# A change to a kernel

A Trainium2 kernel in Tile. Each change is traced through the code before it is run; then its result is given, and at the end why.

## The inputs

From the reference program:

~~~python
kernel_name = 'mk_gnn_resnorm_d1_gnn_r16_466f2a'
~~~

The reference program's inputs, by name, type and shape:

~~~text
x: float32 [3125, 128]
src: int32 [100000]
dst: int32 [100000]
edge_type_5: int32 [100000]
L0_gnn_W_Q: float32 [5, 8, 128, 16]
L0_gnn_W_K: float32 [5, 8, 128, 16]
L0_gnn_W_V: float32 [5, 8, 128, 16]
L0_gnn_attn_bias: float32 [5, 8]
L0_gnn_out_proj_w: float32 [128, 128]
L0_gnn_out_proj_b: float32 [128]
L0_gnn_ln_gamma: float32 [128]
L0_gnn_ln_beta: float32 [128]
~~~

## The kernel

This version passes the check below. Parts that the changes do not touch are left out, as marked.

~~~python
from contextlib import ExitStack
import concourse.bass as bass
import concourse.tile as tile
from concourse import mybir
from concourse._compat import with_exitstack
from concourse.masks import make_identity
F32 = mybir.dt.float32
BF16 = mybir.dt.bfloat16
I32 = mybir.dt.int32
AF = mybir.ActivationFunctionType
ALU = mybir.AluOpType
AX = mybir.AxisListType
PSUM = bass.MemoryType.PSUM
DRAM = bass.MemoryType.DRAM
P = 128
N = 3125
NT = 25
NP = NT * P
R = 5
HEADS = 8
HD = 16
H = 128
E = 100000
C = 782
EP = P * C
NROW = R * NP
QW = H + HEADS
KVW = 2 * H
SW = H + 2 * HEADS
J = 34
NG = C // J
LN_EPS = 1e-5
BIG = 1e30
NEG4 = -4e9
GE = 512
T = GE // P
NGR = -(-E // GE)
HG = 99
HR = NGR - HG
GP = NGR * GE
WN = 25
WR = WN * R
CATCH_UP = ()
RH = 3
D = 64
LW = HEADS + 1
PW = H + HEADS
FAR = 4000
AHEAD = 2
LAG = 8
LAG_H = 7
HALVED = 0
SR = 250
NSR = E // SR
SB = P * E // N // SR
SPAD = 5
QB = 3
KVB = 22
HELD = 21
KVA = 9
@with_exitstack
def gnn_kernel(
    ctx: ExitStack,
# ... lines 64 to 77 left out
):
    nc = tc.nc
    flag = ctx.enter_context(tc.tile_pool(name="flag", bufs=1))
    n_bad_i = flag.tile([1, 1], I32, name="n_bad_i")
# ... lines 82 to 91 left out
def slack(n):
    n = min(n, N)
    e = E * n / N
    return int(5.0 * max(e * (1 - e / E), 0.0) ** 0.5) + 16 if 0 < n < N else 0
def full_at(n, more=0):
    last = E // N * n + slack(n) + more
    return -(-min(E, last) // GE) - 1 if n < N else NGR - 1
def block_of(g, ends=tuple(P * (b + 1) for b in range(NT))):
    return min(
        b for b, n in enumerate(ends)
        if n >= N or E // N * n - slack(n) >= min(E, (g + 1) * GE)
    )
NF = NT - 1 - HALVED
MB = [(P * b, P * (b + 1), None) for b in range(NF)]
for b in range(NF, NT):
    MB += [(n, min(n + P // 2, N), b) for n in range(P * b, min(P * (b + 1), N), P // 2)]
MEND = tuple(n for _, n, _ in MB)
NM = len(MB)
def windowed_path(
    tc, n_bad_i, x, src, dst, edge_type, w_q, w_k, w_v, attn_bias, out_w, out_b, gamma, beta, out
):
    nc = tc.nc
    ctx = ExitStack()
    const = ctx.enter_context(tc.tile_pool(name="const", bufs=1))
    dram = ctx.enter_context(tc.tile_pool(name="dram", bufs=1, space=DRAM))
    kv_d = dram.tile([((NT - 1) * P + 64) * R, KVW], F32, name="kv_d")
    q_d = dram.tile([NP * R, 3 * H], BF16, name="q_d")
    m_d = dram.tile([NP * R, 3 * HEADS], BF16, name="m_d")
    lg_d = dram.tile([GP, LW], F32, name="lg_d")
    key_d = dram.tile([NGR, GE], BF16, name="key_d")
    def keep(name, shape, dt=F32):
        return const.tile(shape, dt, name=name)
# ... lines 124 to 141 left out
    def buffers(those):
        for i in those:
            kvs_[i] = ctx.enter_context(tc.tile_pool(name=f"kvp{i}", bufs=1)).tile(
                [P, T, KVW], F32, name=f"kv{i}"
            )
    at_once = range(KVA)
    buffers(at_once)
    ahead = ctx.enter_context(tc.tile_pool(name="ahead", bufs=3))
    pre = ExitStack()
    load = pre.enter_context(tc.tile_pool(name="load", bufs=1))
    pps = pre.enter_context(tc.tile_pool(name="pps", bufs=1, space=PSUM))
    work = pre.enter_context(tc.tile_pool(name="work", bufs=2))
    full = (NT - 1) * P
    xn = load.tile([P, NT, H], F32, name="xn")
    nc.vector.memset(xn[:, NT - 1, :], 0.0)
    nc.sync.dma_start(xn[:, :4, :], x[: 4 * P].rearrange("(i p) h -> p i h", p=P))
    fr = load.tile([1, NGR + NSR], I32, name="fr")
# ... lines 159 to 169 left out
    wn = load.tile([3 * R * HEADS, H * HD], F32, name="wn")
# ... lines 171 to 179 left out
    lr = load.tile([1, NGR], I32, name="lr")
# ... lines 181 to 186 left out
    base = load.tile([HG, 2], I32, name="base")
    ident = keep("ident", [P, P])
    make_identity(nc, ident)
    def iota(name, pattern, n, base=0, mult=0, dt=F32, pool=const):
        t = pool.tile([P, n], dt, name=name)
        nc.gpsimd.iota(
            t, pattern=pattern, base=base, channel_multiplier=mult,
            allow_small_or_imprecise_dtypes=True,
        )
        return t
    node = iota("node", [[P, NT]], NT, mult=1)
    row_of = iota("row_of", [[0, 1]], 1, mult=1)
    row_at = iota("row_at", [[1, P]], P)
    step = iota("step", [[1, P]], P, mult=-1, pool=load)
    slot = iota("slot", [[1, D]], D)
# ... lines 202 to 212 left out
    nextp = load.tile([P, P], F32, name="nextp")
    nc.vector.tensor_scalar(nextp, step, -1.0, None, op0=ALU.is_equal)
    wrap = load.tile([P, P], F32, name="wrap")
# ... lines 216 to 221 left out
    off = load.tile([1, NT], F32, name="off")
    cap = load.tile([P, NM], F32, name="cap")
# ... lines 224 to 227 left out
    off_h = load.tile([P, NT], F32, name="off_h")
    for b in range(NF, NT - 1):
        nc.gpsimd.memset(off_h[:, b : b + 1], float(slack(P * b + P // 2)))
    warm = load.tile([1, 1], F32, name="warm")
    nc.scalar.copy(warm, eps_t[0:1, :])
    for n in range(8):
        busy = pps.tile([P, 4, P], F32, name="busy", tag="pr", bufs=4)
# ... lines 235 to 239 left out
    for d0 in range(0, HD, 4):
        wp = pps.tile([P, 4, 3, R, HEADS], F32, name="wp", tag="wp", bufs=2)
        for d in range(4):
# ... lines 243 to 245 left out
            )
        copy = nc.vector.tensor_copy if d0 % 8 == 0 else nc.scalar.copy
        for s, to in enumerate((kv_to[:, 0], kv_to[:, 1], q_to)):
            copy(to[:, :, :, d0 : d0 + 4], wp[:, :, s].rearrange("h d r k -> h r k d"))
    def load_rows(name, a, pad):
        t = load.tile([HG, 2, GE], I32, name=name)
        nc.vector.memset(t[:, 1, :], pad)
        nc.scalar.dma_start(t[:, 0, :], a[: HG * GE].rearrange("(g i) -> g i", i=GE))
        nc.scalar.dma_start(
            t[: HR - 1, 1, :], a[HG * GE : (NGR - 1) * GE].rearrange("(g i) -> g i", i=GE)
        )
        rest = E - (NGR - 1) * GE
        nc.scalar.dma_start(
            t[HR - 1 : HR, 1, :rest], a[(NGR - 1) * GE :].rearrange("(g i) -> g i", g=1)
        )
        return t
    dst_r = load_rows("dst_r", dst, FAR)
    typ_r = load_rows("typ_r", edge_type, 0)
    src_r = load_rows("src_r", src, 0)
    firsts = load.tile([P, (NT + 2) * SB], F32, name="firsts")
    nc.vector.memset(firsts[:, :SPAD], -1.0)
    nc.vector.memset(firsts[:, SPAD + NSR :], float(FAR))
    frf = load.tile([1, NGR + NSR], F32, name="frf")
    def begins():
        nc.vector.tensor_copy(frf, fr)
        fp = pps.tile([P, NSR], F32, name="fp", tag="tr", bufs=2)
        nc.tensor.matmul(fp, ones[0:1, :], frf[:, NGR:], start=True, stop=True)
        nc.vector.tensor_copy(firsts[:, SPAD : SPAD + NSR], fp)
    nodes = load.tile([1, NGR - 1], F32, name="nodes")
    def windows_a():
        nc.vector.tensor_copy(first, frf[:, :NGR])
        nc.vector.tensor_scalar_mul(first5, frf[:, :NGR], float(R))
        nc.vector.tensor_tensor(
            nodes, frf[:, 1:NGR], frf[:, : NGR - 1], op=ALU.subtract
        )
    def windows_b():
        fp = pps.tile([P, NGR - 1], F32, name="fp", tag="tr", bufs=2)
        nc.tensor.matmul(fp, ones[0:1, :], nodes, start=True, stop=True)
        shift = load.tile([P, NGR - 1], F32, name="shift")
        nc.vector.tensor_scalar(shift, fp, float(R), row_of, op0=ALU.mult, op1=ALU.subtract)
        nc.vector.tensor_tensor(
            carried[:, 1:, :], shift[:, :, None].to_broadcast([P, NGR - 1, R]),
            less_r[:, None, :].to_broadcast([P, NGR - 1, R]), op=ALU.is_equal,
        )
    grp = load.tile([P, NT], F32, name="grp")
    grp_i = load.tile([P, NT], I32, name="grp_i")
    nodeh = load.tile([P, NT], F32, name="nodeh")
    nc.vector.tensor_scalar_add(nodeh, node, -0.5)
    into = load.tile([P, NT], F32, name="into")
    live = {}
    def window(g, table, engine):
        return nc.values_load(
            table[0:1, g : g + 1],
            engines=[engine],
            min_val=0,
            max_val=(N - 1) * (R if table is first5 else 1),
            skip_runtime_bounds_check_because="destinations are nodes",
        )
    SPE, ACTE = mybir.EngineType.SP, mybir.EngineType.Activation
    def fetch_keys(g):
        kt = ahead.tile([P, T, P], BF16, name="kt")
        nc.sync.dma_start(kt.rearrange("w t p -> w (t p)"), key_d[g].partition_broadcast(P))
        live["kt", g] = kt
    def fetch_q(g):
        qw = ahead.tile([P, 3, H], BF16, name="qw")
        f = window(g, first5, SPE)
        nc.sync.dma_start(qw.rearrange("w s h -> w (s h)"), q_d[bass.ds(f, P), :])
        live["qw", g] = qw
    kept = {}
    def turn(b):
        tp = pps.tile([P, P], F32, name="tp", tag="tr", bufs=2)
        nc.tensor.transpose(tp, xn[:, b, :], ident)
        if b < QB:
            kept[b] = xT = load.tile([P, P], F32, name=f"xT{b}")
        else:
            xT = work.tile([P, P], F32, name="xT", bufs=4)
        nc.vector.tensor_copy(xT, tp)
        return xT
    def table(b, xT):
        n_ = P if b < NT - 1 else 64
        kvs = work.tile([P, R * 2, H], F32, name="kvs", bufs=3)
        wf = wkv.rearrange("h r s c -> h (r s) c")
        for n, (c0, c1) in enumerate(((0, 4), (4, 8), (8, 10))):
            pr = pps.tile([P, 4, H], F32, name="pr", tag="pr", bufs=4)
# ... lines 330 to 332 left out
            if n != 1:
                nc.scalar.copy(kvs[:, c0:c1, :], pr[:, : c1 - c0, :])
            else:
                nc.vector.tensor_copy(kvs[:, c0:c1, :], pr[:, : c1 - c0, :])
        nc.sync.dma_start(
# ... lines 338 to 340 left out
    def rows_of():
        less = load.tile([P, NT, 3, SB], F32, name="less")
        rows = firsts.rearrange("p (b s) -> p b s", s=SB)
        for i in range(3):
            nc.vector.tensor_tensor(
                less[:, :, i, :], rows[:, i : i + NT, :],
                node[:, :, None].to_broadcast([P, NT, SB]), op=ALU.is_lt,
            )
        nc.vector.tensor_reduce(grp, less.rearrange("p b i s -> p b (i s)"), AX.X, ALU.add)
        nc.vector.tensor_tensor(grp, grp, row0, op=ALU.add)
        nc.vector.tensor_scalar(grp, grp, 0.0, None, op0=ALU.max)
        nc.vector.tensor_copy(grp_i, grp)
    def in_row(b):
        dr = work.tile([P, SR], I32, name="dr", bufs=8)
        nc.gpsimd.indirect_dma_start(
            out=dr, out_offset=None, in_=dst.rearrange("(g i) -> g i", i=SR),
            in_offset=bass.IndirectOffsetOnAxis(ap=grp_i[:, b : b + 1], axis=0),
        )
        return dr
    def count(b, dr):
        sign = work.tile([P, SR], F32, name="sign")
        nc.scalar.activation(
            sign, dr, AF.Sign, bias=nodeh[:, b : b + 1], scale=-1.0,
            accum_out=into[:, b : b + 1],
        )
    kvrow = load.tile([HG, 2, GE], F32, name="kvrow")
    keyr = load.tile([HG, 2, GE], F32, name="keyr")
    typr = load.tile([HG, 2, GE], F32, name="typr")
    def keys_a():
        nc.vector.tensor_copy(base, dst_r[:, :, 0])
        basef = load.tile([HG, 2], F32, name="basef")
        nc.vector.tensor_copy(basef, base)
        for s in range(2):
            nc.vector.tensor_scalar(
                keyr[:, s, :], dst_r[:, s, :], basef[:, s : s + 1], float(R),
                op0=ALU.subtract, op1=ALU.mult,
            )
    def keys_b():
        nc.vector.tensor_tensor(keyr, keyr, typ_r, op=ALU.add)
        keyb = load.tile([HG, 2, T, P], BF16, name="keyb")
        nc.vector.tensor_copy(keyb, keyr.rearrange("g s (p t) -> g s t p", t=T))
        nc.scalar.dma_start(key_d[:HG, :], keyb[:, 0].rearrange("g t p -> g (t p)"))
        for p0, p1 in ((0, HR - 1), (HR - 1, HR)):
            nc.scalar.dma_start(
                key_d[HG + p0 : HG + p1, :], keyb[p0:p1, 1].rearrange("g t p -> g (t p)")
            )
    def keys_c():
        nc.vector.scalar_tensor_tensor(
            kvrow.rearrange("g s i -> g (s i)"), src_r.rearrange("g s i -> g (s i)"), float(R),
            typ_r.rearrange("g s i -> g (s i)"), op0=ALU.mult, op1=ALU.add,
        )
        nc.scalar.activation(typr, typ_r, AF.Identity, bias=1.0)
    def along(a, s, put):
        ep = pps.tile([P, T, HG], F32, name="ep", tag="wp", bufs=2)
        for t in range(T):
            nc.tensor.transpose(ep[:, t, :], a[:, s, t::T], ident[:HG, :HG])
        n = HR if s else HG
        put(ep[:, :, :n], slice(s * HG, s * HG + n))
    def put_idx(ep, g):
        nc.vector.tensor_copy(idx[:, :, g], ep)
    def put_key(ep, g):
        nc.scalar.mul(nkey[:, :, g], ep, -1.0)
    def put_typ(ep, g):
        nc.scalar.copy(typ1[:, :, g], ep)
    def sorted_rows():
        srt = load.tile([HG, 2, GE], BF16, name="srt")
        nc.vector.tensor_tensor(
            srt[:, :, : GE - 1], dst_r[:, :, : GE - 1], dst_r[:, :, 1:], op=ALU.is_gt
        )
        nc.vector.tensor_reduce(vio[:HG, 0:1], srt[:, :, : GE - 1], AX.XY, ALU.add)
    def sorted_ends():
        lrf = load.tile([1, 2, NGR], F32, name="lrf")
        nc.vector.tensor_copy(lrf[:, 0, :], lr)
        nc.vector.tensor_tensor(lrf[:, 1, :], lrf[:, 0, :], frf[:, :NGR], op=ALU.subtract)
        nc.vector.tensor_scalar(
            lrf[:, 1, :], lrf[:, 1, :], float(WN - 1), None, op0=ALU.is_gt, op1=ALU.add,
            accum_out=vio[0:1, 1:2],
        )
        nc.vector.tensor_tensor(
            lrf[:, 1, : NGR - 1], lrf[:, 0, : NGR - 1], frf[:, 1:NGR], op=ALU.is_gt
        )
        nc.vector.tensor_reduce(vio[0:1, 2:3], lrf[:, 1, : NGR - 1], AX.X, ALU.add)
    begin = load.tile([P, NT + 1], F32, name="begin")
    degs = load.tile([P, NT], F32, name="degs")
    def starts():
        nc.vector.memset(begin[:, NT:], float(E))
        nc.vector.tensor_scalar(into, into, 0.5, SR / 2, op0=ALU.mult, op1=ALU.add)
        nc.vector.scalar_tensor_tensor(
            begin[:, :NT], grp, float(SR), into, op0=ALU.mult, op1=ALU.add
        )
        nc.vector.tensor_tensor(start_i[:, :NF], begin[:, :NF], cap[:, :NF], op=ALU.min)
        endp = pps.tile([P, NT], F32, name="endp", tag="tr", bufs=2)
        nc.tensor.matmul(endp, nextp, begin[:, :NT], start=True, stop=False)
        nc.tensor.matmul(endp, wrap, begin[:, 1:], start=False, stop=True)
        nc.vector.tensor_tensor(degs, endp, begin[:, :NT], op=ALU.subtract)
        nc.vector.tensor_copy(deg[:, :NF], degs[:, :NF])
    def halves():
        hp = pps.tile([P, 2, 2, NT - NF], F32, name="hp", tag="tr", bufs=2)
        for h in range(2):
            twice = load.tile([P, 2, P // 2], F32, name=f"twice{h}")
# ... lines 441 to 449 left out
        for i, to in enumerate((start_i, deg)):
            for h in range(2):
# ... lines 452 to 454 left out
                if i:
                    nc.vector.tensor_copy(to[:, NF + h :: 2], hp[:, i, h, :m])
                else:
                    nc.vector.tensor_tensor(
                        to[:, NF + h :: 2], hp[:, i, h, :m], cap[:, NF + h :: 2], op=ALU.min
                    )
    def checks():
        many = load.tile([P, NT], F32, name="many")
# ... lines 463 to 465 left out
        dev = load.tile([1, 2, NT], F32, name="dev")
        nc.vector.tensor_tensor(dev[:, 0, :], begin[0:1, :NT], mid[0:1, :], op=ALU.subtract)
        nc.vector.tensor_scalar_mul(dev[:, 1, :], dev[:, 0, :], -1.0)
        nc.vector.tensor_tensor(dev[:, 0, :], dev[:, 0, :], dev[:, 1, :], op=ALU.max)
        nc.vector.tensor_tensor(dev[:, 0, :], dev[:, 0, :], off, op=ALU.is_gt)
        if NF < NT - 1:
            half = slice(P // 2, P // 2 + 1)
            devh = load.tile([P, 2, NT - 1 - NF], F32, name="devh")
# ... lines 474 to 478 left out
            nc.vector.tensor_scalar_mul(dh[:, 1, :], dh[:, 0, :], -1.0)
            nc.vector.tensor_tensor(dh[:, 0, :], dh[:, 0, :], dh[:, 1, :], op=ALU.max)
            nc.vector.tensor_tensor(dh[:, 0, :], dh[:, 0, :], off_h[half, NF : NT - 1], op=ALU.is_gt)
            nc.vector.tensor_reduce(vio[half, 1:2], dh[:, 0, :], AX.X, ALU.add)
        dsum = load.tile([1, 1], F32, name="dsum")
        nc.vector.tensor_reduce(dsum, dev[:, 0, :], AX.X, ALU.add)
        nc.vector.tensor_tensor(vio[0:1, 2:3], vio[0:1, 2:3], dsum, op=ALU.add)
        vp = pps.tile([P, 4], F32, name="vp", tag="tr", bufs=2)
# ... lines 487 to 489 left out
    ow = load.tile([P, H], F32, name="ow")
    def small_loads():
        nc.scalar.dma_start(beta_t, beta.partition_broadcast(P))
        nc.scalar.dma_start(gamma_t, gamma.partition_broadcast(P))
        nc.scalar.dma_start(ow, out_w)
        nc.scalar.dma_start(bias4, attn_bias.partition_broadcast(P))
        nc.scalar.dma_start(lift, out_b.rearrange("(o h) -> o h", o=1))
    def small():
        nc.vector.tensor_scalar_mul(bias4, bias4, 4.0)
        for h in range(2):
            nc.vector.tensor_copy(
                bias_h[h * P // 2 : (h + 1) * P // 2],
                bias4[h * P // 2 : (h + 1) * P // 2, :, h * HEADS // 2 : (h + 1) * HEADS // 2],
            )
        nc.vector.tensor_tensor(lift, lift, beta_t[0:1, :], op=ALU.subtract)
        op_ = pps.tile([P, P], F32, name="op_", tag="tr", bufs=2)
        nc.tensor.transpose(op_, ow, ident)
        nc.scalar.copy(out_wT, op_)
    def first_queries(b):
        q3 = work.tile([P, R, 3, H], BF16, name="q3s", bufs=QB)
        parts = []
        for c0, c1 in ((0, 3), (3, R)):
            pr = pps.tile([P, 4, H], F32, name="pr", tag="pr", bufs=4)[:, : c1 - c0, :]
            nc.tensor.matmul(pr, kept[b], wq[:, c0:c1, :], start=True, stop=True)
            nc.scalar.copy(q3[:, c0:c1, 0, :], pr)
            rem = work.tile([P, 3, H], F32, name="rem", bufs=2)[:, : c1 - c0, :]
# ... lines 516 to 524 left out
    def no_maxima():
        nc.scalar.dma_start(
            m_d.rearrange("(p a) c -> p (a c)", p=P), oT.bitcast(BF16)[:, : NT * R * 3 * HEADS]
        )
# ... lines 529 to 575 left out
    ps = ctx.enter_context(tc.tile_pool(name="ps", bufs=2, space=PSUM))
    buffers(i for i in range(KVB) if i not in at_once)
    hold = ctx.enter_context(tc.tile_pool(name="hold", bufs=HELD))
    flow = ctx.enter_context(tc.tile_pool(name="flow", bufs=2))
    late_flow = ctx.enter_context(tc.tile_pool(name="late_flow", bufs=2))
    def gather(g):
        kv = kvs_[g % KVB]
        for t in range(T):
            nc.gpsimd.indirect_dma_start(
                out=kv[:, t, :], out_offset=None, in_=kv_d[:, :],
                in_offset=bass.IndirectOffsetOnAxis(ap=idx[:, t, g : g + 1], axis=0),
            )
    def fetch_x(name, b):
        n = min(P, N - b * P)
        xb = flow.tile([P, H], F32, name=name, bufs=2 if name == "xq" else 3)
        if n < P:
            nc.vector.memset(xb, 0.0)
        nc.sync.dma_start(xb[:n], x[b * P : b * P + n, :])
        live[name, b] = xb
    def turn_q(b):
        tp = ps.tile([P, P], F32, name="tp", tag="fin", bufs=1)
        nc.tensor.transpose(tp, live.pop(("xq", b)), ident)
        live["tp"] = tp
    def turned(b):
        live["xT", b] = xT = flow.tile([P, P], F32, name="xTq", bufs=1)
        nc.scalar.copy(xT, live.pop("tp"))
        live["q3", b] = flow.tile([P, R, 3, H], BF16, name="q3", bufs=1)
    def queries(b, c0, c1):
        pr = ps.tile([P, c1 - c0, H], F32, name="prq", tag="fin", bufs=1)
        nc.tensor.matmul(pr, live["xT", b], wq[:, c0:c1, :], start=True, stop=True)
        live["pr"] = pr, live["q3", b][:, c0:c1], c1 - c0
    def first_part():
        pr, q3, n = live["pr"]
        nc.scalar.copy(q3[:, :, 0, :], pr)
    def remainder():
        pr, q3, n = live.pop("pr")
        rem = flow.tile([P, 3, H], F32, name="rem", bufs=1)
        nc.vector.tensor_tensor(rem[:, :n], pr, q3[:, :, 0, :], op=ALU.subtract)
        live["rem"] = rem[:, :n], q3
    def second_part():
        rem, q3 = live["rem"]
        nc.scalar.copy(q3[:, :, 1, :], rem)
    def third_part():
        rem, q3 = live.pop("rem")
        nc.vector.tensor_tensor(q3[:, :, 2, :], rem, q3[:, :, 1, :], op=ALU.subtract)
    def store_q(b):
        live.pop(("xT", b))
        nc.sync.dma_start(
            q_d[b * P * R : (b + 1) * P * R, :].rearrange("(p r) c -> p (r c)", r=R),
            live.pop(("q3", b)).rearrange("p r s h -> p (r s h)"),
        )
    def spot(g):
        hot = hold.tile([WR, T, P], BF16, name="hot")
        nc.vector.tensor_scalar(hot, live.pop(("kt", g))[:WR], row_of[:WR], None, op0=ALU.is_equal)
        live["hot", g] = hot
    def spread_q(g):
        hot, qw = live["hot", g], live.pop(("qw", g))
        qe = ps.tile([P, T, H], F32, name="qe")
        for t in range(T):
            for s in range(3):
                nc.tensor.matmul(
                    qe[:, t, :], hot[:, t, :], qw[:WR, s, :], start=(s == 0), stop=(s == 2)
                )
        live["qe", g] = qe
    def types(g):
        lg = hold.tile([P, T, LW], F32, name="lg")
        nc.scalar.copy(lg[:, :, HEADS], typ1[:, :, g])
        live["lg", g] = lg
    def logits(g):
        kv, lg = kvs_[g % KVB], live["lg", g]
        prod = flow.tile([P, T, H], F32, name="prod", bufs=1)
        nc.vector.tensor_tensor(prod, kv[:, :, :H], live.pop(("qe", g)), op=ALU.mult)
        nc.vector.tensor_reduce(
            lg[:, :, :HEADS], prod.rearrange("p t (k d) -> p t k d", d=HD), AX.X, ALU.add
        )
    def store_logits(g):
        nc.sync.dma_start(
            lg_d[g * GE : (g + 1) * GE, :].rearrange("(p t) c -> p (t c)", t=T),
            live["lg", g].rearrange("p t c -> p (t c)"),
        )
    def maxima_load(b):
        ell = late_flow.tile([P, D, LW], F32, name="ell", bufs=1)
        nc.gpsimd.indirect_dma_start(
            out=ell.rearrange("p s c -> p (s c)"), out_offset=None,
            in_=lg_d[: (full_at(MEND[b], D) + 1) * GE, :],
            in_offset=bass.IndirectOffsetOnAxis(ap=start_i[:, b : b + 1], axis=0),
        )
        live["ell", b] = ell
    def maxima(b, c0, c1):
        whole = MB[b][2] is None
        nh = HEADS if whole else HEADS // 2
        if c0 == 0:
            ell = live.pop(("ell", b))
            by_head = ps.tile([P, HEADS, D], F32, name="by_head", bufs=1)[:, :nh]
            if whole:
                nc.scalar.copy(by_head, ell[:, :, :HEADS].rearrange("p s k -> p k s"))
            else:
                for h in range(2):
                    at = slice(h * P // 2, (h + 1) * P // 2)
# ... lines 675 to 677 left out
            mine = late_flow.tile([P, D], F32, name="mine", bufs=1)
# ... lines 679 to 681 left out
            mx = late_flow.tile([P, R, HEADS], F32, name="mx", bufs=1)
            mx = mx.rearrange("p r k -> p (r k)")[:, : R * nh].rearrange("p (r k) -> p r k", k=nh)
            live["max", b] = by_head, mine, mx
        by_head, mine, mx = live["max", b]
        n = c1 - c0
        shut = late_flow.tile([P, R, D], F32, name="shut", bufs=1)
# ... lines 688 to 691 left out
        wl = late_flow.tile([P, RH * HEADS, D], F32, name="wl", tag="wl", bufs=1)
# ... lines 693 to 698 left out
        )
        nc.vector.tensor_reduce(mx[:, c0:c1], wl, AX.X, ALU.max)
        if c1 < R:
            return
        live.pop(("max", b))
        bias = bias4 if whole else bias_h
        nc.vector.tensor_tensor(mx, mx, bias, op=ALU.add)
        nc.vector.scalar_tensor_tensor(mx, mx, NEG4, bias, op0=ALU.max, op1=ALU.subtract)
        m3 = late_flow.tile([P, R, 2, 3, HEADS // 2], BF16, name="m3")
        if whole:
            mxs = mx.rearrange("p r (h k) -> p r h k", h=2)
        else:
            m3, mxs = m3[:, :, :1], mx[:, :, None, :]
        nc.vector.tensor_copy(m3[:, :, :, 0, :], mxs)
# ... lines 713 to 716 left out
    def store_m(b):
        n0, n1, part = MB[b]
        m3 = live.pop(("m3", b))
        to = m_d[n0 * R : (n0 + (P if part is None else P // 2)) * R, :]
        if part is None:
            nc.sync.dma_start(
                to.rearrange("(p r) c -> p (r c)", r=R), m3.rearrange("p r h s k -> p (r h s k)")
            )
        else:
            to = to.rearrange("(p r) (h c) -> h p r c", r=R, h=2)
            for h in range(2):
# ... lines 728 to 731 left out
    def fetch_m(g):
        mw = late_flow.tile([P, 2, 3, HEADS // 2], BF16, name="mw", bufs=4)
        f = window(g, first5, SPE)
        nc.sync.dma_start(mw.rearrange("w h s k -> w (h s k)"), m_d[bass.ds(f, P), :])
        live["mw", g] = mw
    def spread_m(g, times):
        me = ps.tile([P, T, times, 2, HEADS // 2], F32, name="me", tag="me")
        hot, mw = live.pop(("hot", g)), live.pop(("mw", g))
        for t in range(T):
            for s in range(3):
                nc.tensor.matmul(
                    me[:, t], hot[:, t, :],
                    mw[:WR, None, :, s, :].to_broadcast([WR, times, 2, HEADS // 2]),
                    start=(s == 0), stop=(s == 2),
                )
        live["mde", g] = me[:, :, 0].rearrange("p t h k -> p t (h k)")
    def less_max(g):
        mde = live["mde", g]
        nc.vector.tensor_tensor(mde, live.pop(("lg", g))[:, :, :HEADS], mde, op=ALU.subtract)
    def exps(g):
        mde = live["mde", g]
        nc.scalar.activation(mde, mde, AF.Exp, scale=0.25)
    def weigh(g):
        wv, kv = late_flow.tile([P, T, PW], F32, name="wv"), kvs_[g % KVB]
        live["wv", g] = wv
        nc.vector.tensor_tensor(
            wv[:, :, :H].rearrange("p t (k d) -> p t k d", d=HD),
            kv[:, :, H:].rearrange("p t (k d) -> p t k d", d=HD),
            live["mde", g][:, :, :, None].to_broadcast([P, T, HEADS, HD]),
            op=ALU.mult,
        )
    def weights(g):
        nc.scalar.copy(live["wv", g][:, :, H:], live.pop(("mde", g)))
    def places(g, on_dve):
        at = late_flow.tile([P, T, WR], F32, name="at", bufs=3)
        for t in range(T):
            if t < on_dve:
# ... lines 769 to 771 left out
                )
            else:
                nc.scalar.activation(
                    at[:, t, :], row_at[:, :WR], AF.Abs, bias=nkey[:, t, g : g + 1], scale=1.0
# ... lines 776 to 778 left out
    def sums(g, done):
        both = ps.tile([P, PW + WN], F32, name="pp")
# ... lines 781 to 795 left out
    def carry(g):
        if g < NGR - 1:
            pt = late_flow.tile([WR, PW], F32, name="pt")
            nc.scalar.copy(pt, live["pp", g])
            live["pt", g] = pt
    def norm(g):
        pp = live.pop(("pp", g))
        den = late_flow.tile([WR, HEADS], F32, name="den", bufs=1)
        nc.vector.tensor_scalar_add(den, pp[:, H:], 1e-12)
        nc.vector.reciprocal(den, den)
        o5 = late_flow.tile([WR, H], F32, name="o5")
        nc.vector.tensor_tensor(
            o5.rearrange("p (k d) -> p k d", d=HD),
            pp[:, :H].rearrange("p (k d) -> p k d", d=HD),
            den[:, :, None].to_broadcast([WR, HEADS, HD]),
            op=ALU.mult,
        )
        live["o5", g] = o5
    def by_node(g):
        f = window(g, first, ACTE)
        nc.scalar.copy(oT[:, bass.ds(f, WN)], live.pop(("op", g)))
    def project(b):
        n = min(P, N - b * P)
        pj = ps.tile([P, H], F32, name="pj", tag="fin", bufs=1)
        nc.tensor.matmul(pj[:n], oT[:, b * P : b * P + n], out_wT, start=True, stop=False)
        nc.tensor.matmul(pj[:n], ones[0:1, :n], lift, start=False, stop=True)
        live["pj", b] = pj
    def pair():
        return late_flow.tile([P, 2, nc.vector.BN_AGGR_DIM], F32, name="mv", bufs=4)
    def moments(mv, h, n):
        stats = late_flow.tile([P, nc.vector.BN_STATS_DIM], F32, name="stats")
        nc.vector.bn_stats(stats[:n], h)
        nc.vector.bn_aggr(mv[:n], stats[:n])
    def residual(b):
        n = min(P, N - b * P)
        if ("mv", b) not in live:
            live["mv", b] = pair()
            nc.vector.memset(live["mv", b], 0.0)
        xb = live["xr", b]
        nc.vector.tensor_tensor(xb[:n], xb[:n], beta_t[:n], op=ALU.add)
        h = late_flow.tile([P, H], F32, name="h", bufs=3)
        nc.vector.tensor_tensor(h[:n], live.pop(("pj", b))[:n], xb[:n], op=ALU.add)
        moments(live["mv", b][:, 0, :], h[:n], n)
        live["h", b] = h
    def roots(b):
        sd = late_flow.tile([P, 2], F32, name="sd")
        nc.scalar.activation(sd, live["mv", b][:, :, 1], AF.Sqrt, bias=eps_t, scale=1.0)
        live["sd", b] = sd
    def norms(b):
        sd, mv = live.pop(("sd", b)), live.pop(("mv", b))
        nc.vector.reciprocal(sd, sd)
        if b < NT:
            n = min(P, N - b * P)
            h = live.pop(("h", b))
            nc.vector.scalar_tensor_tensor(
                h[:n], h[:n], mv[:n, 0, 0:1], gamma_t[:n], op0=ALU.subtract, op1=ALU.mult
            )
            y = late_flow.tile([P, H], F32, name="y")
            nc.vector.scalar_tensor_tensor(
                y[:n], h[:n], sd[:n, 0:1], live.pop(("xr", b))[:n], op0=ALU.mult, op1=ALU.add
            )
            if ("mv", b + 1) not in live:
                live["mv", b + 1] = pair()
                nc.vector.memset(live["mv", b + 1], 0.0)
            nxt = live["mv", b + 1]
            moments(nxt[:, 1, :], y[:n], n)
            live["y", b] = y
        if b:
            n = min(P, N - (b - 1) * P)
            z = late_flow.tile([P, H], F32, name="z")
            nc.vector.tensor_scalar(
                z[:n], live.pop(("y", b - 1))[:n], mv[:n, 1, 0:1], sd[:n, 1:2],
                op0=ALU.subtract, op1=ALU.mult,
            )
            live["z", b - 1] = z
    def store_z(b):
        n = min(P, N - b * P)
        nc.sync.dma_start(out[b * P : b * P + n, :], live.pop(("z", b))[:n, :])
    step_of, n = {}, 0
    for g in range(NGR):
        step_of[g] = n
        n += 2 if g in CATCH_UP else 1
    group_at = {k: g for g, k in step_of.items()}
    final = step_of[NGR - 1]
    def lag(b):
        return LAG if MB[b][2] is None else LAG_H
    full_step = [step_of[full_at(n, D)] for n in MEND]
    ready = [full_step[b] + lag(b) for b in range(NM)]
    at_k, k = {}, 0
    for v in range(NGR):
        k = max(k + 1, ready[block_of(v, MEND)])
        at_k[v] = k
    v_at = {k: v for v, k in at_k.items()}
    last_k = at_k[NGR - 1]
    done_at = {b: at_k[full_at(P * (b + 1))] + 4 for b in range(NT)}
    for b in range(1, NT):
        done_at[b] = max(done_at[b], done_at[b - 1] + 1)
    root_at = {b: d + 2 for b, d in done_at.items()}
    for b in range(NT):
        if final - 1 <= root_at[b] <= last_k:
            root_at[b] = max(last_k, root_at[b - 1]) + 1
    root_at[NT] = root_at[NT - 1] + 2
    norm_at = {b: r + (r < final - 1) for b, r in root_at.items()}
    q_from = []
    for b in range(NT):
        f = step_of[min(g for g in range(NGR) if min(block_of(g) + 1, NT - 1) >= b)] - 10
        while any(f <= d <= f + 2 for d in done_at.values()):
            f -= 1
        q_from.append(f)
# ... lines 905 to 908 left out
    for k in range(-2, root_at[NT] + 2):
# ... lines 910 to 914 left out
        if -2 in q_step:
            fetch_x("xq", q_step[-2])
        for b in range(NT):
            if done_at[b] - 1 == k:
                fetch_x("xr", b)
            if norm_at[b + 1] + 1 == k:
# ... lines 921 to 926 left out
        for u in range(NGR):
            if max(at_k[u] - 3, ready[block_of(u, MEND)] - 2) == k:
                fetch_m(u)
        while gathered < NGR - 1 and step_of[gathered + 1] <= k + (AHEAD if k < final - 16 else 1):
            gathered += 1
            gather(gathered)
        for b in range(NM):
            if full_step[b] + 1 == k:
                maxima_load(b)
        for b in range(NT):
            if done_at[b] + 1 == k:
                residual(b)
        if v_at.get(k - 4) is not None:
            by_node(v_at[k - 4])
        if v_at.get(k - 2) is not None:
            carry(v_at[k - 2])
        if 1 in q_step:
# ... lines 944 to 948 left out
        if v_at.get(k + 1) is not None:
            spread_m(v_at[k + 1], 8 if k + 1 in group_at else 12)
        if v_at.get(k - 1) is not None or v_at.get(k - 3) is not None:
            sums(v_at.get(k - 1), v_at.get(k - 3))
# ... lines 953 to 960 left out
            weights(v)
        if k + 1 in group_at:
            types(group_at[k + 1])
        if v_at.get(k - 2) is not None:
            norm(v_at[k - 2])
        if g is not None:
            logits(g)
            store_logits(g)
        if k + 2 in group_at:
            spot(group_at[k + 2])
        if v_at.get(k + 1) is not None:
            places(v_at[k + 1], 2 if k >= final - 1 else 0)
        if 3 in q_step or 4 in q_step:
            third_part()
        if 2 in q_step or 3 in q_step:
            remainder()
        for b in range(NM):
# ... lines 978 to 982 left out
            if ready[b] - 4 == k:
                maxima(b, 4 if whole else 0, R)
        for b in range(NT):
            if done_at[b] == k:
                project(b)
        for b in range(NT + 1):
            if root_at[b] == k:
                roots(b)
            if norm_at[b] == k:
# ... lines 992 to 1016 left out
):
    nc = tc.nc
    const = ctx.enter_context(tc.tile_pool(name="const", bufs=1))
    dram = ctx.enter_context(tc.tile_pool(name="dram", bufs=1, space=DRAM))
    ps = ctx.enter_context(tc.tile_pool(name="ps", bufs=1, space=PSUM))
    q_tab = dram.tile([NROW + 1, QW], F32, name="q_tab")
    kv_tab = dram.tile([NROW + 1, KVW], F32, name="kv_tab")
    presorted = dram.tile([EP, 2], I32, name="presorted")
    by_pair = dram.tile([EP, 2], I32, name="by_pair")
    states = dram.tile([EP + 1, SW], F32, name="states")
    edges = ctx.enter_context(tc.tile_pool(name="edges", bufs=1))
    pay = edges.tile([P, C, 2], I32, name="pay")
    pos = edges.tile([P, C], F32, name="pos")
    pos_i = edges.tile([P, C], I32, name="pos_i")
    ones_c = edges.tile([P, C], F32, name="ones_c")
    nc.vector.memset(ones_c, 1.0)
    load_ctx = ExitStack()
    load = load_ctx.enter_context(tc.tile_pool(name="load", bufs=1))
    def load_edges(name, a, pad):
        t = load.tile([P, C], I32, name=name)
        nc.vector.memset(t, pad)
        for p0, p1 in ((0, 112), (112, 127)):
            rows = a[p0 * C : p1 * C]
            nc.sync.dma_start(t[p0:p1, :], rows.rearrange("(p c) -> p c", c=C))
        rest = E - 127 * C
        nc.sync.dma_start(t[127:128, :rest], a[127 * C : E].rearrange("(p c) -> p c", p=1))
        return t
    dst_t = load_edges("dst_t", dst, 0)
    typ_t = load_edges("typ_t", edge_type, R)
    src_t = load_edges("src_t", src, 0)
    x_t = const.tile([P, NT, H], F32, name="x_t")
# ... lines 1048 to 1051 left out
    ident = const.tile([P, P], F32, name="ident")
    make_identity(nc, ident)
    step_i = const.tile([P, P], I32, name="step_i")
    nc.gpsimd.iota(step_i, pattern=[[1, P]], base=0, channel_multiplier=-1)
    lane = const.tile([P, P], BF16, name="lane")
# ... lines 1057 to 1059 left out
    row0 = const.tile([P, 1], F32, name="row0")
# ... lines 1061 to 1067 left out
    before = const.tile([P, P], F32, name="before")
    nc.vector.tensor_scalar(before, step_i, 0.0, None, op0=ALU.is_gt)
    upto = const.tile([P, P], F32, name="upto")
    nc.vector.tensor_scalar(upto, step_i, 0.0, None, op0=ALU.is_ge)
    ones = const.tile([P, P], F32, name="ones")
    nc.vector.memset(ones, 1.0)
    zeros = const.tile([1, KVW], F32, name="zeros")
# ... lines 1075 to 1084 left out
    def scatter(table, group):
        for j in range(C):
            st = nc.gpsimd.indirect_dma_start(
                out=table[:, :],
                out_offset=bass.IndirectOffsetOnAxis(ap=pos_i[:, j : j + 1], axis=0),
                in_=pay[:, j, :],
                in_offset=None,
            )
            tc.declare_no_dep(st.ins, group=group, reason="every edge has a row of its own")
            tc.add_to_no_dep_group(group, st.ins)
    digit = load.tile([P, C], I32, name="digit")
    here = load.tile([P, C], F32, name="here")
    run = load.tile([P, C], F32, name="run")
    off = load.tile([P, 1], F32, name="off")
    so_far = load.tile([P, 1], F32, name="so_far")
    value = load.tile([P, 1], F32, name="value")
    def rank_by_digit(n_values):
# ... lines 1102 to 1104 left out
        with tc.For_i(0, n_values, 1):
            nc.vector.tensor_scalar(here, digit, value, None, op0=ALU.is_equal)
            nc.vector.tensor_tensor_scan(run, ones_c, here, 0.0, op0=ALU.mult, op1=ALU.add)
            both = ps.tile([P, 2], F32, name="small", tag="small", bufs=2)
# ... lines 1109 to 1124 left out
    gamma_t = const.tile([P, H], F32, name="gamma_t")
    nc.sync.dma_start(gamma_t, gamma.partition_broadcast(P))
    beta_t = const.tile([P, H], F32, name="beta_t")
    nc.sync.dma_start(beta_t, beta.partition_broadcast(P))
    out_b_t = const.tile([P, H], F32, name="out_b_t")
    nc.sync.dma_start(out_b_t, out_b.partition_broadcast(P))
    eps_t = const.tile([P, 1], F32, name="eps_t")
    nc.vector.memset(eps_t, LN_EPS)
    def transposed(in_, name):
        t = ps.tile([P, P], F32, name=name, tag="tr", bufs=2)
        nc.tensor.transpose(t, in_, ident)
        return t
    out_wT = const.tile([P, H], F32, name="out_wT")
    with tc.tile_pool(name="proj", bufs=2) as proj:
        w = proj.tile([P, 3 * R, H], F32, name="w", bufs=1)
# ... lines 1140 to 1145 left out
        bias4 = proj.tile([P, R, HEADS], F32, name="bias4", bufs=1)
        nc.scalar.dma_start(bias4, attn_bias.partition_broadcast(P))
        nc.vector.tensor_scalar_mul(bias4, bias4, 4.0)
        ow = proj.tile([P, H], F32, name="ow", bufs=1)
# ... lines 1150 to 1153 left out
        for i in range(NT):
            xT = proj.tile([P, P], F32, name="xT")
            nc.vector.tensor_copy(xT, transposed(x_t[:, i, :], "xT_ps"))
            qs = proj.tile([P, R, QW], F32, name="qs")
            kvs = proj.tile([P, R, 2, H], F32, name="kvs")
            kvf = kvs.rearrange("p r s h -> p (r s) h")
            for n, (b0, b1) in enumerate(((0, 4), (4, 7), (7, 11), (11, 15))):
                pr = ps.tile([P, 4, H], F32, name="pr", bufs=3)
# ... lines 1162 to 1167 left out
                elif n == 2:
                    nc.scalar.copy(kvf[:, 2:6, :], pr)
                else:
                    nc.vector.tensor_copy(kvf[:, 6:10, :], pr)
            nc.vector.tensor_copy(qs[:, :, H:], bias4)
            nc.sync.dma_start(q_rows[i * P : (i + 1) * P], qs)
            nc.sync.dma_start(kv_rows[i * P : (i + 1) * P], kvs.rearrange("p r s h -> p r (s h)"))
    last_i = const.tile([P, P], I32, name="last_i")
    with tc.tile_pool(name="hist", bufs=2) as hist:
        digit_i = hist.tile([P, 2, C], I32, name="digit_i", bufs=1)
        nc.vector.tensor_scalar(digit_i[:, 0, :], pay[:, :, 1], P - 1, None, op0=ALU.bitwise_and)
        nc.vector.tensor_scalar(digit_i[:, 1, :], pay[:, :, 1], 7, None, op0=ALU.arith_shift_right)
        digits = hist.tile([P, 2, C], BF16, name="digits", bufs=1)
        nc.vector.tensor_copy(digits, digit_i)
        table = ps.tile([P, P], F32, name="table", tag="acc")
        for g in range(NG):
            hot = hist.tile([P, 2, J, P], BF16, name="hot")
# ... lines 1185 to 1199 left out
        n_edges = hist.tile([P, P], F32, name="n_edges", bufs=1)
        nc.vector.tensor_copy(n_edges, table)
        ends = ps.tile([P, 2, P], F32, name="ends", tag="acc")
        nc.tensor.matmul(ends[:, 0, :], upto, n_edges, start=True, stop=True)
        nc.tensor.matmul(ends[:, 1, :], ones, n_edges, start=True, stop=True)
        first = hist.tile([P, P + 1], F32, name="first", bufs=1)
# ... lines 1206 to 1210 left out
        last = hist.tile([P, P], F32, name="last", bufs=1)
# ... lines 1212 to 1214 left out
    idx = edges.tile([P, C, 2], I32, name="idx")
    nc.sync.dma_start(idx, by_pair.rearrange("(p c) w -> p c w", c=C))
    reset = edges.tile([P, C], F32, name="reset")
# ... lines 1218 to 1220 left out
    trail = const.tile([P, SW], F32, name="trail")
    state_rows = states[:EP].rearrange("(p c) w -> p c w", c=C)
    with tc.tile_pool(name="flow", bufs=2) as flow:
        old = None
        for g in range(NG):
            j0 = g * J
            q = flow.tile([P, J, QW], F32, name="q")
            kv = flow.tile([P, J, KVW], F32, name="kv")
# ... lines 1229 to 1238 left out
            st = flow.tile([P, J, SW], F32, name="st")
# ... lines 1240 to 1243 left out
            lg = flow.tile([P, J, HEADS], F32, name="lg")
# ... lines 1245 to 1248 left out
            for k in range(HEADS):
                nc.vector.tensor_tensor_scan(
                    m[:, :, k],
                    rs,
                    lg[:, :, k],
                    0.0 if old is None else old[:, J - 1, H + HEADS + k : H + HEADS + k + 1],
                    op0=ALU.add,
                    op1=ALU.max,
                )
            nc.vector.tensor_scalar_max(m, m, NEG4)
            ex = flow.tile([P, 2, J, HEADS], F32, name="ex")
            nc.vector.tensor_tensor(ex[:, 1], lg, m, op=ALU.subtract)
            if old is None:
                nc.vector.memset(ex[:, 0, 0, :], 0.0)
            else:
                nc.vector.tensor_tensor(
                    ex[:, 0, 0, :], old[:, J - 1, H + HEADS :], m[:, 0, :], op=ALU.subtract
# ... lines 1266 to 1283 left out
            for c in range(H + HEADS):
                k = c // HD if c < H else c - H
                nc.vector.tensor_tensor_scan(
                    st[:, :, c],
                    ex[:, 0, :, k],
                    st[:, :, c],
                    0.0 if old is None else old[:, J - 1, c : c + 1],
                    op0=ALU.mult,
                    op1=ALU.add,
# ... lines 1293 to 1296 left out
    with tc.tile_pool(name="carry", bufs=1) as carry:
        key0 = carry.tile([P, 1], F32, name="key0")
        nc.vector.tensor_copy(key0, idx[:, 0, 1:2])
        key1 = carry.tile([P, 1], F32, name="key1")
        nc.vector.tensor_copy(key1, idx[:, C - 1, 1:2])
        same = carry.tile([P, P], F32, name="same")
# ... lines 1303 to 1310 left out
        shut = carry.tile([P, P], F32, name="shut")
# ... lines 1312 to 1315 left out
        wide = carry.tile([P, HEADS, P], F32, name="wide")
# ... lines 1317 to 1319 left out
        cm = carry.tile([P, HEADS], F32, name="cm")
        nc.vector.tensor_reduce(cm, wide, AX.X, ALU.max)
        part = carry.tile([P, HEADS, P], F32, name="part")
        for k in range(HEADS):
            row = transposed(cm[:, k : k + 1].to_broadcast([P, P]), "cm_row")
            nc.vector.tensor_scalar(
                part[:, k, :], row, tm[:, k : k + 1], 0.0, op0=ALU.subtract, op1=ALU.max
            )
        nc.scalar.activation(part, part, AF.Exp, scale=-0.25)
# ... lines 1329 to 1331 left out
        came = ps.tile([P, H + HEADS], F32, name="came", tag="acc")
# ... lines 1333 to 1337 left out
        lead = carry.tile([P, C], F32, name="lead")
        nc.vector.tensor_scalar(lead, idx[:, :, 1], key0, None, op0=ALU.is_equal)
        end = carry.tile([P, 1], F32, name="end")
        nc.vector.tensor_reduce(end, lead, AX.X, ALU.add)
        end_i = carry.tile([P, 1], I32, name="end_i")
        nc.vector.tensor_tensor(end_i, end, row0, op=ALU.add)
        got = carry.tile([P, SW], F32, name="got")
# ... lines 1345 to 1350 left out
        new = carry.tile([P, SW], F32, name="new")
        nm = new[:, H + HEADS :]
        nc.vector.tensor_tensor(nm, got[:, H + HEADS :], cm, op=ALU.max)
        f = carry.tile([P, 2, HEADS], F32, name="f")
        nc.vector.tensor_tensor(f[:, 0, :], got[:, H + HEADS :], nm, op=ALU.subtract)
        nc.vector.tensor_tensor(f[:, 1, :], cm, nm, op=ALU.subtract)
        nc.scalar.activation(f, f, AF.Exp, scale=0.25)
        add = carry.tile([P, H + HEADS], F32, name="add")
# ... lines 1359 to 1375 left out
    with tc.tile_pool(name="node", bufs=3) as node:
        def normed(y, h):
            stats = node.tile([P, nc.vector.BN_STATS_DIM], F32, name="stats")
            nc.vector.bn_stats(stats, h)
            mv = node.tile([P, nc.vector.BN_AGGR_DIM], F32, name="mv")
            nc.vector.bn_aggr(mv, stats)
            sd = node.tile([P, 1], F32, name="sd")
            nc.scalar.activation(sd, mv[:, 1:2], AF.Sqrt, bias=eps_t, scale=1.0)
            nc.vector.reciprocal(sd, sd)
            nc.vector.tensor_scalar(y, h, mv[:, 0:1], sd, op0=ALU.subtract, op1=ALU.mult)
        for i in range(NT):
            sg = node.tile([P, R, SW], F32, name="sg")
# ... lines 1388 to 1395 left out
            den = node.tile([P, R, HEADS], F32, name="den")
            nc.vector.tensor_scalar_add(den, sg[:, :, H : H + HEADS], 1e-12)
            nc.vector.reciprocal(den, den)
            o5 = node.tile([P, R, HEADS, HD], F32, name="o5")
# ... lines 1400 to 1406 left out
            o = node.tile([P, H], F32, name="o")
            nc.vector.tensor_reduce(o, o5.rearrange("p r k d -> p (k d) r"), AX.X, ALU.add)
            oT = node.tile([P, P], F32, name="oT")
            nc.scalar.copy(oT, transposed(o, "o_ps"))
            pj = ps.tile([P, H], F32, name="pj", tag="pr", bufs=3)
            nc.tensor.matmul(pj, oT, out_wT, start=True, stop=True)
            h = node.tile([P, H], F32, name="h")
            nc.vector.tensor_tensor(h, pj, out_b_t, op=ALU.add)
            nc.vector.tensor_tensor(h, h, x_t[:, i, :], op=ALU.add)
            y = node.tile([P, H], F32, name="y")
# ... lines 1417 to 1420 left out
            z = node.tile([P, H], F32, name="z")
# ... lines 1422 to 1424 left out
_INS = [
# ... lines 1426 to 1438 left out
def kernel(**inputs):
# ... lines 1440 to 1444 left out
    for name in _INS:
        a = np.ascontiguousarray(inputs[name])
        arrays[f"in_{name}"] = a
        args.append(
            nc.dram_tensor(f"in_{name}", a.shape, mybir.dt.from_np(a.dtype), kind="ExternalInput").ap()
        )
    args.append(nc.dram_tensor("out_0", (N, H), F32, kind="ExternalOutput").ap())
    with tile.TileContext(nc) as tc:
        gnn_kernel(tc, *args)
    r = run_bass_kernel_spmd(nc, [arrays], core_ids=[0])
    return r.results[0]["out_0"]
~~~

## The check

Each version is built for the chip and then run in the instruction-level simulator with its race detector on. The run must end, and the outputs must be finite and agree with the reference within bounds. A version can fail by a data race, a semaphore race, a deadlock, NaN or inf, wrong values, a read of memory that it has not written, or a refusal by the build. The simulator fills memory that was never written with NaN and refuses most reads of bytes that still belong to an earlier tile. Tile gives a tile its slot at its first write; tiles of one tag take their slots in the order in which the code first writes them, while other ready work may be reordered; a deadlock over slots is found when the kernel is built. The race detector takes semaphore waits and drains, with what follows from them, as order. Queue order serves between TensorE's matmuls and transposes, except in the row-tile case below; on another engine it does not order a compute instruction's write after an earlier compute instruction's read, whatever the distance. It also counts as data races, when nothing orders them, two engines on one PSUM bank and 32-partition quadrant, reads included; two matmuls from different row tiles of one tiling mode into one bank and quadrant; and two Pool instructions in which different Q7 cores both read or both write the same 16 partitions, the cores being counted from each operand's start partition. A wait on an engine's compute instruction covers its earlier compute instructions. Most reads of SBUF or PSUM bytes last written under another tensor's name are refused, padding included.

## Change 1, to the kernel above

~~~diff
--- before.py
+++ after.py
@@ -46,7 +46,7 @@
 LW = HEADS + 1
 PW = H + HEADS
 FAR = 4000
-AHEAD = 2
+AHEAD = 3
 LAG = 8
 LAG_H = 7
 HALVED = 0
@@ -55,7 +55,7 @@
 SB = P * E // N // SR
 SPAD = 5
 QB = 3
-KVB = 22
+KVB = 23
 HELD = 21
 KVA = 9
 @with_exitstack
@@ -587,7 +587,7 @@
             )
     def fetch_x(name, b):
         n = min(P, N - b * P)
-        xb = flow.tile([P, H], F32, name=name, bufs=2 if name == "xq" else 3)
+        xb = flow.tile([P, H], F32, name=name, bufs=2 if name == "xq" else 5)
         if n < P:
             nc.vector.memset(xb, 0.0)
         nc.sync.dma_start(xb[:n], x[b * P : b * P + n, :])
@@ -821,7 +821,7 @@
         nc.tensor.matmul(pj[:n], ones[0:1, :n], lift, start=False, stop=True)
         live["pj", b] = pj
     def pair():
-        return late_flow.tile([P, 2, nc.vector.BN_AGGR_DIM], F32, name="mv", bufs=4)
+        return late_flow.tile([P, 2, nc.vector.BN_AGGR_DIM], F32, name="mv", bufs=6)
     def moments(mv, h, n):
         stats = late_flow.tile([P, nc.vector.BN_STATS_DIM], F32, name="stats")
         nc.vector.bn_stats(stats[:n], h)
@@ -833,7 +833,7 @@
             nc.vector.memset(live["mv", b], 0.0)
         xb = live["xr", b]
         nc.vector.tensor_tensor(xb[:n], xb[:n], beta_t[:n], op=ALU.add)
-        h = late_flow.tile([P, H], F32, name="h", bufs=3)
+        h = late_flow.tile([P, H], F32, name="h", bufs=5)
         nc.vector.tensor_tensor(h[:n], live.pop(("pj", b))[:n], xb[:n], op=ALU.add)
         moments(live["mv", b][:, 0, :], h[:n], n)
         live["h", b] = h
@@ -892,8 +892,8 @@
         done_at[b] = max(done_at[b], done_at[b - 1] + 1)
     root_at = {b: d + 2 for b, d in done_at.items()}
     for b in range(NT):
-        if final - 1 <= root_at[b] <= last_k:
-            root_at[b] = max(last_k, root_at[b - 1]) + 1
+        if root_at[b] >= final - 1:
+            root_at[b] = max(root_at[b], last_k + 2, root_at[b - 1] + 1)
     root_at[NT] = root_at[NT - 1] + 2
     norm_at = {b: r + (r < final - 1) for b, r in root_at.items()}
     q_from = []
@@ -933,9 +933,6 @@
         for b in range(NM):
             if full_step[b] + 1 == k:
                 maxima_load(b)
-        for b in range(NT):
-            if done_at[b] + 1 == k:
-                residual(b)
         if v_at.get(k - 4) is not None:
             by_node(v_at[k - 4])
         if v_at.get(k - 2) is not None:
@@ -963,6 +960,9 @@
             types(group_at[k + 1])
         if v_at.get(k - 2) is not None:
             norm(v_at[k - 2])
+        for b in range(NT):
+            if done_at[b] + 1 == k:
+                residual(b)
         if g is not None:
             logits(g)
             store_logits(g)
~~~

### Trace

1. Hunks in order.
- `AHEAD` 2 to 3: `gather(g)` is traced at step g-3 while `k < final - 16`; touches `kvs_[g % KVB]`, `idx`, `kv_d`.
- `KVB` 22 to 23: one more pool `kvp22`, tile [128, 4, 256] F32; ring index `g % KVB`.
- `xr` bufs 3 to 5 in `flow`, [128,128] F32.
- `mv` bufs 4 to 6 in `late_flow`.
- `h` bufs 3 to 5 in `late_flow`, [128,128] F32.
- `root_at`: every root at or after `final - 1` becomes `max(root_at[b], last_k + 2, root_at[b-1] + 1)`; `norm_at` follows.
- `residual(b)` moves within step `done_at[b] + 1` from before `by_node` to after `norm`; touches PSUM tag `fin` (bufs=1), `xr`, `h`, `mv`.

2. Constants. NGR = ceil(100000/512) = 196. `CATCH_UP` is empty, so `step_of[g] = g`, final = 195. HALVED = 0 gives NF = 24; MEND = 128, ..., 3072, then 3136 clipped: entries (3072, 3125 limited by `min(n + 64, N)` = 3125). The range is `range(3072, 3125, 64)`, one entry, so NM = 25 and the last has part 24, lag 7.

3. Ring of kv buffers. The tiles are allocated once and reused by index, so trace order decides what `weigh(v)` reads. Does `gather(v + KVB)` get traced before `weigh(v)`? The gather is traced at k = v + 23 - 3 = v + 20; before the change k = v + 22 - 2 = v + 20. In the tail, with lookahead 1, it is v + 22 against v + 21 before, so later. `weigh(v)` stays at `at_k[v]`, which no hunk alters. A number check: slack(128) = int(5·sqrt(3928)) + 16 = 329; `full_at(128, 64)` = ceil(4489/512) - 1 = 8, ready[0] = 16, at_k[0] = 16, below 20. Mid table: slack(1536) = 790 + 16 = 806; full_at = ceil(50022/512) - 1 = 97, ready[11] = 105. The first group of block 11: block 10 covers up to 45056 - 802 = 44254, so g = 86; at_k[86] = 105 = v + 19, below v + 20. The margin of one step is kept by raising both constants together.

4. First gathers. Groups 0 to 8 use buffers 0..8 from `at_once`. Buffer 22 is first written by `gather(22)` at k = 19, after `buffers(i for i in range(KVB) if i not in at_once)`, and read by `logits(22)` at k = 22. All four `t` slices are written before that. The start value of `gathered` is left out.

5. SBUF space. Added bytes per partition: kv 4·256·4 = 4096; `xr` 2·512 = 1024; `h` 1024; `mv` two small slots. About 6.1 KiB more. Visible main-phase total:
- kv: 23·4096 = 94208.
- `hold`: hot 1024·21 = 21504, lg 144→160·21 = 3360.
- `ahead`: kt 3072, qw 2304.
- `flow`: xq 1024, xr 2560, xTq 512, q3 3840, rem 1536, prod 2048 = 11520.
- `late_flow`: ell 2304, mine 256, mx 160, shut 1280, wl 24·256 = 6144, m3 512, mw 256, wv 2·2176 = 4352, at 3·2016 = 6048, pt 1088, den 32, o5 1024, stats and mv about 300, h 2560, sd 64, y 1024, z 1024 = about 28400.
- `const`, seen by use: carried 196·5·4 = 3920 or more, oT about 12600, idx and nkey 3136 each, typ1 1568, wq 2560, wkv 5120, ident, row_at, ones, out_wT, beta_t, gamma_t, lift 512 each, first tables 1600: about 37200.

Sum about 201600 bytes, 197 KiB. The Trainium skill, page "SBUF — State Buffer", gives about 208 KiB usable, 212992 bytes. The visible margin is about 11 KB. The `keep` lines 124 to 141 are left out, so the total cannot be closed. If `carried` were wider than assumed the margin would shrink, but its last axis broadcasts to R. The risk stays open but is not shown.

6. Tail schedule. Block 23: slack(3072) = int(5·sqrt(1667)) + 16 = 220; `full_at(3072, 64)` = ceil(98588/512) - 1 = 192, ready[23] = 200; ready[24] = 195 + 7 = 202. Block 23 covers up to 98304 - 220 = 98084, so g ≤ 190; at_k[191] ≥ 202, last_k ≥ 206. Block 22: slack(2944) = 369 + 16 = 385, covers 93823, g ≤ 182; at_k[183] = 200 at least, so at_k[190] = 207, at_k[195] = 212 = last_k (block 22 starts at g = 174 with ready[22] = ceil(94657/512) - 1 + 8 = 192, at_k[182] = 200, so at_k[183] = 201). That corrects the run by one: at_k[v] = v + 18, last_k = 213, provided earlier blocks add no more; block 21 starts at g = 166 with ready 176 + 8 = 184, also v + 18.

7. `done_at`: block 20: full_at(2688): slack 548 + 16 = 564, ceil(86580/512) - 1 = 169, done 191, root 193, below 194, kept. Block 21: slack(2816) = 471 + 16 = 487, g = 176, done 198. Block 22: g = 184, done 206. Block 23: g = 192, done 214. Block 24: done 217. New roots: 21→215, 22→216, 23→217, 24→219, root[25] = 221. Before: 214, 215, 216, 219. `norm_at` equals the root there.

8. Are the tiles ready and the slots enough? `residual(23)` at 215 precedes roots(23) at 217; `residual(24)` at 218 precedes 219. `xr` live: 21 (197..215), 22 (205..216), 23 (213..217), 24 (216..219): at most 3 or 4, against 5. `h`: 21, 22, 23 live at 215, against 5. `mv`: mv21 from norms(20), mv22 from residual(22), mv23 at 215, mv24 from norms(23) at 217, mv25 at 219: three live, against 6. `y` with bufs 2: y20 is held until norms(21), where y21 is written and y20 read for z. `norms` stays in increasing b, so mv[b+1][:,1] is written before roots(b+1). Stores follow at `norm_at[b + 1] + 1`; the last is 222, inside `range(-2, 223)`.

9. Moved `residual`. `pj` is written at step done_at and now read later in step done_at + 1. Does another `fin` tile get written between? `turn_q` and `queries` share the tag. `q_from` moves f until no done_at lies in f..f+2. Some q_step offsets are left out (910 to 914, 921 to 926, 944 to 948, 992 to 1016). From the printed order, `1 in q_step` handles the turn, `remainder` at q_step 2 and 3 consumes `prq`. A `fin` write at step d+1 with f = d+1 is possible if offset 1 sits at f. Then the TensorE transpose waits for residual's VectorE read. Residual's operands are only `pj`, `xr`, `beta_t` and slots of `h`, `mv`, `stats`; none depends on `tp`. No cycle appears in the printed lines.

10. `project(b)` reads `oT` after `by_node` of its last group in the same step, unchanged. PSUM tags and banks are unchanged; no new operand appears.

11. Weighing. The ring keeps its margin (step 3), the tail slots suffice (step 8). The riskiest access is `gather(v + 23)` over `kvs_[v % KVB]`, closed by `KVB = 23` matching `AHEAD = 3`. Open risks: SBUF space, then a `fin` slot deadlock. Neither is shown, so a pass is expected.

Verdict before the run: it passes the check (chance of passing: 62 in 100).

### Result

The version passed the check. It also gave the right result on a Trainium2 chip.

## Why change 1 passed

A near version deadlocked:

~~~text
DeadlockException: Deadlock detected!
Tile h_20012 (needed by I-20013, InstTensorTensor from kernel.py::837) is waiting for a slot of tag 'h' (without tag= or offset=, a tile's tag is its name) of pool 'late_flow' (bufs=3); all of that tag's slots are held by h_18888, h_19329, h_19718.
If the tiles on a line above must be live at the same time, raise bufs= for their tag or give some of them another tag.
  line 1452, in kernel: with tile.TileContext(nc) as tc:
~~~

From that version to this one:

~~~diff
--- before.py
+++ after.py
@@ -822,5 +822,5 @@
         live["pj", b] = pj
     def pair():
-        return late_flow.tile([P, 2, nc.vector.BN_AGGR_DIM], F32, name="mv", bufs=4)
+        return late_flow.tile([P, 2, nc.vector.BN_AGGR_DIM], F32, name="mv", bufs=6)
     def moments(mv, h, n):
         stats = late_flow.tile([P, nc.vector.BN_STATS_DIM], F32, name="stats")
@@ -834,5 +834,5 @@
         xb = live["xr", b]
         nc.vector.tensor_tensor(xb[:n], xb[:n], beta_t[:n], op=ALU.add)
-        h = late_flow.tile([P, H], F32, name="h", bufs=3)
+        h = late_flow.tile([P, H], F32, name="h", bufs=5)
         nc.vector.tensor_tensor(h[:n], live.pop(("pj", b))[:n], xb[:n], op=ALU.add)
         moments(live["mv", b][:, 0, :], h[:n], n)
~~~

The tight place is the `h` tag in the tail. `k = max(k + 1, ready[block_of(v, MEND)])` never lets the lag shrink. It is 19 at group 86 (`at_k[86]` = 105), so `last_k` = 214. `done_at` for blocks 20 to 24 is 192, 199, 207, 215, 218. Block 20's root, 194, equals `final - 1`, so it is deferred too: `max(root_at[b], last_k + 2, root_at[b - 1] + 1)` gives 216 to 220.

`residual(23)` writes its `h` in step 216, before `norms(20)` later in that step reads block 20's `h` for the last time. Four `h` tiles overlap. `h = late_flow.tile([P, H], F32, name="h", bufs=5)` holds them.

The near version had `bufs=3`: `h_20012` waits while `h_18888, h_19329, h_19718` hold every slot, likely blocks 23 and 20, 21, 22. The rule is from the message: tiles of one tag that must be live together need that many `bufs`. The message does not name what keeps `norms(20)` from running earlier. The diff also raises `mv` from 4 to 6; the message does not name that tag, and by the count four `mv` tiles overlap. The build gave no program.

The original kernel passed with three slots because `max(last_k, root_at[b - 1]) + 1` put `norms(20)` at 215, one step before `residual(23)`. `bufs=4` fits the count but is not run.

The trace in hindsight. Step 8 decided it, on a wrong count that five slots cover.
- Step 6: "v + 18, last_k = 213" is v + 19, 214; "ready 176 + 8 = 184" is 185; "starts at g = 174" is 175; `at_k` of groups 182, 183 and 190 is 201, 202 and 209.
- Step 7: "done 191, root 193, below 194, kept" is 192, 194, deferred. The others are 199, 207, 215, 218; new roots 216 to 220, then 222. "Before: 214, 215, 216, 219" is 216, 217, 217, 220, with block 20 at 215.
- Step 8: `h` "21, 22, 23 live at 215" is four at 216; `mv` "three live" is four; "the last is 222" is 223, inside `range(-2, 224)`. `residual(23)` and `residual(24)` stand at 216 and 219, not 215 and 218. The `xr` list omits block 20 (191..216) and its ranges are 198..217, 206..218, 214..219, 217..220, four live. mv21 comes from `residual(21)`, not `norms(20)`; mv24 comes from `residual(24)` at 219, and mv25 at 220.

Step 11 ranked the kv ring riskiest and missed `h`. Step 5 guessed `const`; step 9 rested on left-out offsets. The build settles both doubts: space and `fin` slots.

To carry over. When a change moves the step at which a tile is last read, recompute the schedule tables exactly, boundary comparisons and running maxima included. Then count each tag's overlapping tiles against `bufs`, using the order of writer and releaser inside one step.
